# Feature transform moved to bf16 operands with weights split in three, plus a check of the inputs' low halves and a conditional fp32 second run

A Trainium2 kernel in raw Bass, reviewed for correctness before it was run.

## The reference

~~~python
import numpy as np
import jax
import jax.numpy as jnp
def _softmax(x, axis=-1):
    return jax.nn.softmax(x, axis=axis)
def _gelu(x):
    return jax.nn.gelu(x, approximate=True)
def _silu(x):
    return jax.nn.silu(x)
def _sigmoid(x):
    return jax.nn.sigmoid(x)
def _layernorm(x, axis=-1, eps=1e-05):
    m = jnp.mean(x, axis=axis, keepdims=True)
    v = jnp.var(x, axis=axis, keepdims=True)
    return (x - m) / jnp.sqrt(v + eps)
def _scatter_add(tgt, idx, src, axis=0):
    return tgt.at[idx].add(src)
def _segment_sum(src, seg, n):
    return jax.ops.segment_sum(src, seg, n)
kernel_name = 'mk_rec_standalone_d1_rec_r8_93072a'
def setup_inputs(seed: int=0):
    np.random.seed(seed)
    _w = jnp.asarray
    def _rec_inputs():
        import jax
        import jax.numpy as jnp
        _rk = jax.random.key(seed)
        r_us = jax.random.bernoulli(jax.random.fold_in(_rk, 1), 0.5044, (1024, 1)).astype(jnp.float32)
        r_them = jax.random.bernoulli(jax.random.fold_in(_rk, 2), 0.4956, (1024, 1)).astype(jnp.float32)
        r_w_in = jax.random.bernoulli(jax.random.fold_in(_rk, 3), 0.0007304, (1024, 5128)).astype(jnp.float32)
        r_b_in = jax.random.bernoulli(jax.random.fold_in(_rk, 4), 0.0007336, (1024, 5128)).astype(jnp.float32)
        return (r_us, r_them, r_w_in, r_b_in)
    r_us, r_them, r_w_in, r_b_in = _rec_inputs()
    def _L0_rec_setup():
        import jax, jax.numpy as jnp
        import numpy as np
        INPUTS = 5128
        L1, L2, L3 = (128, 32, 32)
        B = 512
        ACTIVE_P = 30.0 / INPUTS
        key = jax.random.key(seed)
        ks = jax.random.split(key, 10)
        us = jax.random.randint(ks[0], (B, 1), 0, 2).astype(jnp.float32)
        them = 1.0 - us
        def sparse_feats(k):
            k1, k2 = jax.random.split(k)
            mask = jax.random.bernoulli(k1, ACTIVE_P, (B, INPUTS))
            return mask.astype(jnp.float32)
        w_in = sparse_feats(ks[1])
        b_in = sparse_feats(ks[2])
        s = 0.02
        W_ft = jax.random.normal(ks[3], (INPUTS, L1), dtype=jnp.float32) * s
        b_ft = jax.random.normal(ks[4], (L1,), dtype=jnp.float32) * s
        W1 = jax.random.normal(ks[5], (2 * L1, L2), dtype=jnp.float32) * s
        b1 = jax.random.normal(ks[6], (L2,), dtype=jnp.float32) * s
        W2 = jax.random.normal(ks[7], (L2, L3), dtype=jnp.float32) * s
        b2 = jax.random.normal(ks[8], (L3,), dtype=jnp.float32) * s
        Wo = jax.random.normal(ks[9], (L3, 1), dtype=jnp.float32) * s
        bo = jnp.zeros((1,), dtype=jnp.float32)
        return {'us': us, 'them': them, 'w_in': w_in, 'b_in': b_in, 'W_ft': W_ft, 'b_ft': b_ft, 'W1': W1, 'b1': b1, 'W2': W2, 'b2': b2, 'Wo': Wo, 'bo': bo}
    _L0_rec_all = _L0_rec_setup()
    _L0_rec_in = {k: v for k, v in _L0_rec_all.items() if k in ('W_ft', 'b_ft', 'W1', 'b1', 'W2', 'b2', 'Wo', 'bo')}
    del _L0_rec_all
    return {'r_us': r_us, 'r_them': r_them, 'r_w_in': r_w_in, 'r_b_in': r_b_in, 'L0_rec_W_ft': _L0_rec_in['W_ft'], 'L0_rec_b_ft': _L0_rec_in['b_ft'], 'L0_rec_W1': _L0_rec_in['W1'], 'L0_rec_b1': _L0_rec_in['b1'], 'L0_rec_W2': _L0_rec_in['W2'], 'L0_rec_b2': _L0_rec_in['b2'], 'L0_rec_Wo': _L0_rec_in['Wo'], 'L0_rec_bo': _L0_rec_in['bo']}
def reference(r_us, r_them, r_w_in, r_b_in, L0_rec_W_ft, L0_rec_b_ft, L0_rec_W1, L0_rec_b1, L0_rec_W2, L0_rec_b2, L0_rec_Wo, L0_rec_bo):
    import jax
    import jax.numpy as jnp
    def _L0_rec_ref(us, them, w_in, b_in, W_ft, b_ft, W1, b1, W2, b2, Wo, bo):
        import jax, jax.numpy as jnp
        import numpy as np
        INPUTS = 5128
        L1, L2, L3 = (128, 32, 32)
        B = 512
        ACTIVE_P = 30.0 / INPUTS
        w = w_in @ W_ft + b_ft
        b = b_in @ W_ft + b_ft
        l0 = us * jnp.concatenate([w, b], axis=1) + them * jnp.concatenate([b, w], axis=1)
        l0 = jnp.clip(l0, 0.0, 1.0)
        l1 = jnp.clip(l0 @ W1 + b1, 0.0, 1.0)
        l2 = jnp.clip(l1 @ W2 + b2, 0.0, 1.0)
        return l2 @ Wo + bo
    y = _L0_rec_ref(r_us, r_them, r_w_in, r_b_in, L0_rec_W_ft, L0_rec_b_ft, L0_rec_W1, L0_rec_b1, L0_rec_W2, L0_rec_b2, L0_rec_Wo, L0_rec_bo)
    return y
_drawn_inputs = setup_inputs
def setup_inputs(seed=0):
    import zlib
    import numpy as np
    out = dict(_drawn_inputs(seed))
    spreads = {}
    factors = {}
    for name, (base, spread) in spreads.items():
        noise = np.random.default_rng([zlib.crc32(name.encode()), seed]).standard_normal(out[name].shape)
        drawn = base * np.exp(spread * noise) if base else spread * noise
        out[name] = jnp.asarray(drawn.astype(out[name].dtype))
    for name, factor in factors.items():
        out[name] = (out[name] * factor).astype(out[name].dtype)
    return out
~~~

## The kernel before

This version passed the check below.

~~~python
from contextlib import ExitStack
import concourse.bass as bass
from concourse import mybir
F32 = mybir.dt.float32
ALU = mybir.AluOpType
P = 128
ROWS = 1024
FEATS = 5128
L1, L2, L3 = 128, 32, 32
GROUPS = 4
GR = ROWS // GROUPS
GC = 2 * GR
T = 4
CHUNKS = FEATS // (P * T)
REM = FEATS - CHUNKS * T * P
def build(nc, x_main, x_rem, w_main, w_rem, b_ft, us, them, W1, b1, W2, b2, Wo, bo, out):
    with ExitStack() as ctx:
        def sb(name, shape, dt=F32):
            return ctx.enter_context(nc.sbuf_tensor(name, shape, dt))
        def sem(name):
            return ctx.enter_context(nc.semaphore(name))
        x_ring = sb("x_ring", [P, CHUNKS, T, GC])
        w_sb = sb("w_sb", [P, CHUNKS, T, L1])
        xr_sb = sb("xr_sb", [32, GROUPS, GC])
        wr_sb = sb("wr_sb", [32, L1])
        ut_row = sb("ut_row", [1, 2, ROWS])
        ones_row = sb("ones_row", [1, GR])
        ut = sb("ut", [P, 2, ROWS])
        w1_sb = sb("w1_sb", [P, 2, L2])
        b1_sb = sb("b1_sb", [1, L2])
        w2_sb = sb("w2_sb", [P, L3])
        wo_sb = sb("wo_sb", [P, 1])
        by_us = sb("by_us", [P, 2, GR])
        by_them = sb("by_them", [P, 2, GR])
        mixed = sb("mixed", [P, 2, GR])
        l0 = sb("l0", [P, 2, GR])
        l1 = sb("l1", [P, GR])
        l2 = sb("l2", [P, GR])
        y_sb = sb("y_sb", [1, ROWS])
        ft = ctx.enter_context(nc.psum_tensor("ft", [P, GROUPS, GC], F32))
        bc = ctx.enter_context(nc.psum_tensor("bc", [P, 4, 512], F32))
        h1, h2, hy = bc[0:L2, 0, 0:GR], bc[0:L3, 1, 0:GR], bc[0:1, 2, 0:GR]
        x_landed = [sem(f"x_landed{c}") for c in range(CHUNKS)]
        slot_used = [sem(f"slot_used{c}") for c in range(CHUNKS)]
        w_landed = [sem(f"w_landed{c}") for c in range(CHUNKS)]
        zero_filled = sem("zero_filled")
        rem_landed = sem("rem_landed")
        ut_landed = sem("ut_landed")
        head_landed = sem("head_landed")
        ones_set = sem("ones_set")
        ut_spread = sem("ut_spread")
        ut_copied = sem("ut_copied")
        ft_done = sem("ft_done")
        mix_step = sem("mix_step")
        l0_ready = sem("l0_ready")
        h1_done = sem("h1_done")
        l1_ready = sem("l1_ready")
        h2_done = sem("h2_done")
        l2_ready = sem("l2_ready")
        hy_done = sem("hy_done")
        y_ready = sem("y_ready")
        out_stored = sem("out_stored")
        block = ctx.enter_context(nc.Block())
        @block.sync
        def _(sp):
            for c in range(CHUNKS):
                sp.dma_start(w_sb[:, c], w_main[c]).then_inc(w_landed[c], 16)
                sp.dma_start(x_ring[:, c], x_main[0, c]).then_inc(x_landed[c], 16)
            with sp.Fori(1, GROUPS) as g:
                for c in range(CHUNKS):
                    sp.wait_ge(slot_used[c], g)
                    sp.dma_start(x_ring[:, c], x_main[g, c]).then_inc(x_landed[c], 16)
            sp.wait_ge(y_ready, GROUPS)
            sp.dma_start(out, y_sb[:, :]).then_inc(out_stored, 16)
            sp.wait_ge(out_stored, 16)
        @block.gpsimd
        def _(pool):
            nc.gpsimd.memset(xr_sb[:], 1.0).then_inc(zero_filled, 1)
            nc.gpsimd.memset(wr_sb[:], 0.0).then_inc(zero_filled, 1)
            nc.gpsimd.memset(w2_sb[:], 0.0).then_inc(zero_filled, 1)
            nc.gpsimd.memset(wo_sb[:], 0.0).then_inc(zero_filled, 1)
        @block.scalar
        def _(act):
            act.dma_start(ut_row[:, 0], us).then_inc(ut_landed, 16)
            act.dma_start(ut_row[:, 1], them).then_inc(ut_landed, 16)
            act.wait_ge(zero_filled, 4)
            act.dma_start(xr_sb[0:REM, :, :], x_rem).then_inc(rem_landed, 16)
            act.dma_start(wr_sb[0:REM, :], w_rem).then_inc(rem_landed, 16)
            act.dma_start(wr_sb[REM:REM + 1, :], b_ft).then_inc(rem_landed, 16)
            for dst, src in ((w1_sb[:], W1), (b1_sb[:], b1), (w2_sb[0:L2], W2), (w2_sb[L2:L2 + 1], b2),
                             (wo_sb[0:L3], Wo), (wo_sb[L3:L3 + 1], bo)):
                act.dma_start(dst, src).then_inc(head_landed, 16)
            for h in range(4):
                act.wait_ge(ut_spread, h + 1)
                nc.scalar.copy(ut[:, h // 2, 512 * (h % 2):512 * (h % 2) + 512], bc[:, h]).then_inc(ut_copied, 1)
        @block.tensor
        def _(pe):
            def transform(g, first):
                for c in range(CHUNKS):
                    if first:
                        pe.wait_ge(w_landed[c], 16)
                    pe.wait_ge(x_landed[c], 16 * (g + 1))
                    for t in range(T):
                        mm = nc.tensor.matmul(ft[:, g], w_sb[:, c, t], x_ring[:, c, t],
                                              start=(c == 0 and t == 0), stop=False)
                    mm.then_inc(slot_used[c], 1)
                    if not first:
                        if c == 2:
                            head_1(g - 1)
                        if c == 3:
                            head_2(g - 1)
                        if c == 4:
                            head_y(g - 1)
                if first:
                    pe.wait_ge(rem_landed, 48)
                nc.tensor.matmul(ft[:, g], wr_sb[:, :], xr_sb[:, g], start=False, stop=True).then_inc(ft_done, 1)
            def head_1(g):
                nc.tensor.matmul(h1, b1_sb[:, :], ones_row[:, :], start=True, stop=False)
                pe.wait_ge(l0_ready, g + 1)
                nc.tensor.matmul(h1, w1_sb[:, 0], l0[:, 0], start=False, stop=False)
                nc.tensor.matmul(h1, w1_sb[:, 1], l0[:, 1], start=False, stop=True).then_inc(h1_done, 1)
            def head_2(g):
                pe.wait_ge(l1_ready, g + 1)
                nc.tensor.matmul(h2, w2_sb[:, :], l1[:, :], start=True, stop=True).then_inc(h2_done, 1)
            def head_y(g):
                pe.wait_ge(l2_ready, g + 1)
                nc.tensor.matmul(hy, wo_sb[:, :], l2[:, :], start=True, stop=True).then_inc(hy_done, 1)
            pe.wait_ge(ones_set, 1)
            pe.wait_ge(ut_landed, 32)
            for h in range(4):
                nc.tensor.matmul(bc[:, h], ones_row[:, 0:P], ut_row[:, h // 2, 512 * (h % 2):512 * (h % 2) + 512],
                                 start=True, stop=True).then_inc(ut_spread, 1)
            transform(0, True)
            pe.wait_ge(head_landed, 96)
            pe.wait_ge(ut_copied, 4)
            with pe.Fori(1, GROUPS) as g:
                transform(g, False)
            head_1(GROUPS - 1)
            head_2(GROUPS - 1)
            head_y(GROUPS - 1)
        @block.vector
        def _(dve):
            nc.vector.memset(ones_row[:], 1.0).then_inc(ones_set, 1)
            nc.vector.memset(l1[:], 1.0).then_inc(ones_set, 1)
            nc.vector.memset(l2[:], 1.0).then_inc(ones_set, 1)
            dve.wait_ge(ones_set, 3)
            dve.wait_ge(ut_copied, 4)
            with dve.Fori(0, GROUPS) as g:
                u = ut[:, 0:1, bass.ts(g, GR)].to_broadcast([P, 2, GR])
                t = ut[:, 1:2, bass.ts(g, GR)].to_broadcast([P, 2, GR])
                acc = ft[:, g].rearrange("p (s r) -> p s r", s=2)
                dve.wait_ge(ft_done, g + 1)
                nc.vector.tensor_tensor(by_us[:], acc, u, ALU.mult).then_inc(mix_step, 1)
                nc.vector.tensor_tensor(by_them[:], acc, t, ALU.mult).then_inc(mix_step, 1)
                dve.wait_ge(mix_step, 4 * g + 2)
                nc.vector.tensor_tensor(mixed[:, 0], by_us[:, 0], by_them[:, 1], ALU.add).then_inc(mix_step, 1)
                nc.vector.tensor_tensor(mixed[:, 1], by_us[:, 1], by_them[:, 0], ALU.add).then_inc(mix_step, 1)
                dve.wait_ge(mix_step, 4 * g + 4)
                nc.vector.tensor_scalar(l0[:], mixed[:], 0.0, 1.0, ALU.max, ALU.min).then_inc(l0_ready, 1)
                dve.wait_ge(h1_done, g + 1)
                nc.vector.tensor_scalar(l1[0:L2, :], h1, 0.0, 1.0, ALU.max, ALU.min).then_inc(l1_ready, 1)
                dve.wait_ge(h2_done, g + 1)
                nc.vector.tensor_scalar(l2[0:L3, :], h2, 0.0, 1.0, ALU.max, ALU.min).then_inc(l2_ready, 1)
                dve.wait_ge(hy_done, g + 1)
                nc.vector.tensor_copy(y_sb[:, bass.ts(g, GR)], hy).then_inc(y_ready, 1)
def kernel(r_us, r_them, r_w_in, r_b_in, L0_rec_W_ft, L0_rec_b_ft, L0_rec_W1, L0_rec_b1, L0_rec_W2, L0_rec_b2,
           L0_rec_Wo, L0_rec_bo):
    import numpy as np
    import concourse.bacc as bacc
    from concourse.bass_utils import run_bass_kernel_spmd
    flat = CHUNKS * T * P
    both = np.stack([np.asarray(r_w_in), np.asarray(r_b_in)])
    w_ft = np.asarray(L0_rec_W_ft)
    main = both[:, :, :flat].reshape(2, GROUPS, GR, CHUNKS, T, P).transpose(1, 3, 5, 4, 0, 2)
    rem = both[:, :, flat:].reshape(2, GROUPS, GR, REM).transpose(3, 1, 0, 2)
    arrays = {
        "x_main": main.reshape(GROUPS, CHUNKS, P, T, GC),
        "x_rem": rem.reshape(REM, GROUPS, GC),
        "w_main": w_ft[:flat].reshape(CHUNKS, T, P, L1).transpose(0, 2, 1, 3),
        "w_rem": w_ft[flat:],
        "b_ft": np.asarray(L0_rec_b_ft).reshape(1, L1),
        "us": np.asarray(r_us).reshape(1, ROWS),
        "them": np.asarray(r_them).reshape(1, ROWS),
        "W1": np.asarray(L0_rec_W1).reshape(2, L1, L2).transpose(1, 0, 2),
        "b1": np.asarray(L0_rec_b1).reshape(1, L2),
        "W2": np.asarray(L0_rec_W2),
        "b2": np.asarray(L0_rec_b2).reshape(1, L3),
        "Wo": np.asarray(L0_rec_Wo),
        "bo": np.asarray(L0_rec_bo).reshape(1, 1),
    }
    arrays = {name: np.ascontiguousarray(a) for name, a in arrays.items()}
    nc = bacc.Bacc("TRN2", target_bir_lowering=False, num_devices=1)
    args = [nc.dram_tensor(name, a.shape, mybir.dt.from_np(a.dtype), kind="ExternalInput").ap()
            for name, a in arrays.items()]
    out = nc.dram_tensor("out", (1, ROWS), F32, kind="ExternalOutput").ap()
    build(nc, *args, out)
    got = run_bass_kernel_spmd(nc, [arrays], core_ids=[0]).results[0]["out"]
    return got.reshape(ROWS, 1)
~~~

## The change

The large feature matmul runs on bf16 operands instead of fp32. Each weight is cut into three bf16 parts that sum to it exactly, and the inputs are read through their upper 16 bits, which is exact for 0/1 data. ScalarE sums the lower 16 bits of every input tile, and those sums are reduced to one flag, `redo`. If any low half is nonzero, all engines that matter repeat the four groups with the original fp32 matmuls and store the output again.

~~~diff
--- before.py
+++ after.py
@@ -1,8 +1,13 @@
 from contextlib import ExitStack
 import concourse.bass as bass
 from concourse import mybir
 F32 = mybir.dt.float32
+BF16 = mybir.dt.bfloat16
+U16 = mybir.dt.uint16
+I32 = mybir.dt.int32
+ACT = mybir.ActivationFunctionType
+AX_X = mybir.AxisListType.X
 ALU = mybir.AluOpType
 P = 128
 ROWS = 1024
 FEATS = 5128
@@ -12,18 +17,34 @@
 GC = 2 * GR
 T = 4
 CHUNKS = FEATS // (P * T)
 REM = FEATS - CHUNKS * T * P
+PART = 32
+PARTS = 3
+MAX_PASSES = 2 * GROUPS
+def upper(ap):
+    return ap.bitcast(BF16)[..., 1::2]
+def lower(ap):
+    return ap.bitcast(U16)[..., 0::2]
 def build(nc, x_main, x_rem, w_main, w_rem, b_ft, us, them, W1, b1, W2, b2, Wo, bo, out):
     with ExitStack() as ctx:
         def sb(name, shape, dt=F32):
             return ctx.enter_context(nc.sbuf_tensor(name, shape, dt))
         def sem(name):
             return ctx.enter_context(nc.semaphore(name))
         x_ring = sb("x_ring", [P, CHUNKS, T, GC])
         w_sb = sb("w_sb", [P, CHUNKS, T, L1])
-        xr_sb = sb("xr_sb", [32, GROUPS, GC])
-        wr_sb = sb("wr_sb", [32, L1])
+        w_rest = sb("w_rest", [P, CHUNKS, T, L1])
+        w_low = sb("w_low", [P, CHUNKS, T, L1], BF16)
+        xr_sb = sb("xr_sb", [PARTS * PART, GROUPS, GC])
+        wr_sb = sb("wr_sb", [PARTS * PART, L1])
+        wr_rest = sb("wr_rest", [PARTS * PART, L1])
+        wr_parts = sb("wr_parts", [PARTS * PART, L1], BF16)
+        low_sums = sb("low_sums", [P, GROUPS * CHUNKS + 1])
+        low_copy = sb("low_copy", [P, T, GC], BF16)
+        low_max = sb("low_max", [P, 1])
+        ones_col = sb("ones_col", [P, 1])
+        redo = sb("redo", [1, 1], I32)
         ut_row = sb("ut_row", [1, 2, ROWS])
         ones_row = sb("ones_row", [1, GR])
         ut = sb("ut", [P, 2, ROWS])
         w1_sb = sb("w1_sb", [P, 2, L2])
@@ -39,11 +60,16 @@
         y_sb = sb("y_sb", [1, ROWS])
         ft = ctx.enter_context(nc.psum_tensor("ft", [P, GROUPS, GC], F32))
         bc = ctx.enter_context(nc.psum_tensor("bc", [P, 4, 512], F32))
         h1, h2, hy = bc[0:L2, 0, 0:GR], bc[0:L3, 1, 0:GR], bc[0:1, 2, 0:GR]
+        low_total = bc[0:1, 3, 0:1]
         x_landed = [sem(f"x_landed{c}") for c in range(CHUNKS)]
         slot_used = [sem(f"slot_used{c}") for c in range(CHUNKS)]
         w_landed = [sem(f"w_landed{c}") for c in range(CHUNKS)]
+        x_checked = [sem(f"x_checked{c}") for c in range(CHUNKS)]
+        w_rested = sem("w_rested")
+        w_split = sem("w_split")
+        wr_step = sem("wr_step")
         zero_filled = sem("zero_filled")
         rem_landed = sem("rem_landed")
         ut_landed = sem("ut_landed")
         head_landed = sem("head_landed")
@@ -59,8 +85,12 @@
         l2_ready = sem("l2_ready")
         hy_done = sem("hy_done")
         y_ready = sem("y_ready")
         out_stored = sem("out_stored")
+        rem_checked = sem("rem_checked")
+        low_maxed = sem("low_maxed")
+        low_totalled = sem("low_totalled")
+        redo_known = sem("redo_known")
         block = ctx.enter_context(nc.Block())
         @block.sync
         def _(sp):
             for c in range(CHUNKS):
@@ -68,12 +98,22 @@
                 sp.dma_start(x_ring[:, c], x_main[0, c]).then_inc(x_landed[c], 16)
             with sp.Fori(1, GROUPS) as g:
                 for c in range(CHUNKS):
                     sp.wait_ge(slot_used[c], g)
+                    sp.wait_ge(x_checked[c], g)
                     sp.dma_start(x_ring[:, c], x_main[g, c]).then_inc(x_landed[c], 16)
             sp.wait_ge(y_ready, GROUPS)
             sp.dma_start(out, y_sb[:, :]).then_inc(out_stored, 16)
             sp.wait_ge(out_stored, 16)
+            sp.wait_ge(redo_known, 1)
+            with sp.If(sp.value_load(redo[:, :], min_val=0, max_val=1) != 0):
+                with sp.Fori(GROUPS, MAX_PASSES) as r:
+                    for c in range(CHUNKS):
+                        sp.wait_ge(slot_used[c], r)
+                        sp.dma_start(x_ring[:, c], x_main[r - GROUPS, c]).then_inc(x_landed[c], 16)
+                sp.wait_ge(y_ready, MAX_PASSES)
+                sp.dma_start(out, y_sb[:, :]).then_inc(out_stored, 16)
+                sp.wait_ge(out_stored, 32)
         @block.gpsimd
         def _(pool):
             nc.gpsimd.memset(xr_sb[:], 1.0).then_inc(zero_filled, 1)
             nc.gpsimd.memset(wr_sb[:], 0.0).then_inc(zero_filled, 1)
@@ -83,27 +123,46 @@
         def _(act):
             act.dma_start(ut_row[:, 0], us).then_inc(ut_landed, 16)
             act.dma_start(ut_row[:, 1], them).then_inc(ut_landed, 16)
             act.wait_ge(zero_filled, 4)
-            act.dma_start(xr_sb[0:REM, :, :], x_rem).then_inc(rem_landed, 16)
-            act.dma_start(wr_sb[0:REM, :], w_rem).then_inc(rem_landed, 16)
-            act.dma_start(wr_sb[REM:REM + 1, :], b_ft).then_inc(rem_landed, 16)
+            for k in range(0, PARTS * PART, PART):
+                act.dma_start(xr_sb[k:k + REM, :, :], x_rem).then_inc(rem_landed, 16)
+                act.dma_start(wr_sb[k:k + REM, :], w_rem).then_inc(rem_landed, 16)
+                act.dma_start(wr_sb[k + REM:k + REM + 1, :], b_ft).then_inc(rem_landed, 16)
             for dst, src in ((w1_sb[:], W1), (b1_sb[:], b1), (w2_sb[0:L2], W2), (w2_sb[L2:L2 + 1], b2),
                              (wo_sb[0:L3], Wo), (wo_sb[L3:L3 + 1], bo)):
                 act.dma_start(dst, src).then_inc(head_landed, 16)
             for h in range(4):
                 act.wait_ge(ut_spread, h + 1)
                 nc.scalar.copy(ut[:, h // 2, 512 * (h % 2):512 * (h % 2) + 512], bc[:, h]).then_inc(ut_copied, 1)
+            def sum_low(g, c):
+                act.wait_ge(x_landed[c], 16 * (g + 1))
+                nc.scalar.activation(low_copy[:], lower(x_ring[:, c]), ACT.Copy,
+                                     accum_out=low_sums[:, bass.ds(g * CHUNKS + c, 1)]).then_inc(x_checked[c], 1)
+            with act.Fori(0, GROUPS) as g:
+                for c in range(CHUNKS):
+                    sum_low(g, c)
+            act.wait_ge(rem_landed, 16 * 3 * PARTS)
+            act.wait_ge(ones_set, 4)
+            nc.scalar.activation(low_copy[0:REM], lower(xr_sb[0:REM]), ACT.Copy,
+                                 accum_out=low_sums[0:REM, GROUPS * CHUNKS:]).then_inc(rem_checked, 1)
         @block.tensor
         def _(pe):
             def transform(g, first):
                 for c in range(CHUNKS):
                     if first:
                         pe.wait_ge(w_landed[c], 16)
                     pe.wait_ge(x_landed[c], 16 * (g + 1))
                     for t in range(T):
-                        mm = nc.tensor.matmul(ft[:, g], w_sb[:, c, t], x_ring[:, c, t],
-                                              start=(c == 0 and t == 0), stop=False)
+                        nc.tensor.matmul(ft[:, g], upper(w_sb[:, c, t]), upper(x_ring[:, c, t]),
+                                         start=(c == 0 and t == 0), stop=False)
+                    if first:
+                        pe.wait_ge(w_split, c + 1)
+                    for t in range(T):
+                        nc.tensor.matmul(ft[:, g], upper(w_rest[:, c, t]), upper(x_ring[:, c, t]),
+                                         start=False, stop=False)
+                        mm = nc.tensor.matmul(ft[:, g], w_low[:, c, t], upper(x_ring[:, c, t]),
+                                              start=False, stop=False)
                     mm.then_inc(slot_used[c], 1)
                     if not first:
                         if c == 2:
                             head_1(g - 1)
@@ -111,10 +170,21 @@
                             head_2(g - 1)
                         if c == 4:
                             head_y(g - 1)
                 if first:
-                    pe.wait_ge(rem_landed, 48)
-                nc.tensor.matmul(ft[:, g], wr_sb[:, :], xr_sb[:, g], start=False, stop=True).then_inc(ft_done, 1)
+                    pe.wait_ge(rem_landed, 16 * 3 * PARTS)
+                    pe.wait_ge(wr_step, 5)
+                nc.tensor.matmul(ft[:, g], wr_parts[:, :], upper(xr_sb[:, g]), start=False,
+                                 stop=True).then_inc(ft_done, 1)
+            def transform_general(r, g):
+                for c in range(CHUNKS):
+                    pe.wait_ge(x_landed[c], 16 * (r + 1))
+                    for t in range(T):
+                        mm = nc.tensor.matmul(ft[:, g], w_sb[:, c, t], x_ring[:, c, t],
+                                              start=(c == 0 and t == 0), stop=False)
+                    mm.then_inc(slot_used[c], 1)
+                nc.tensor.matmul(ft[:, g], wr_sb[0:PART, :], xr_sb[0:PART, g], start=False,
+                                 stop=True).then_inc(ft_done, 1)
             def head_1(g):
                 nc.tensor.matmul(h1, b1_sb[:, :], ones_row[:, :], start=True, stop=False)
                 pe.wait_ge(l0_ready, g + 1)
                 nc.tensor.matmul(h1, w1_sb[:, 0], l0[:, 0], start=False, stop=False)
@@ -137,33 +207,72 @@
                 transform(g, False)
             head_1(GROUPS - 1)
             head_2(GROUPS - 1)
             head_y(GROUPS - 1)
+            pe.wait_ge(low_maxed, 1)
+            nc.tensor.matmul(low_total, low_max[:, :], ones_col[:, :], start=True, stop=True).then_inc(low_totalled, 1)
+            pe.wait_ge(redo_known, 1)
+            with pe.If(pe.value_load(redo[:, :], min_val=0, max_val=1) != 0):
+                with pe.Fori(GROUPS, MAX_PASSES) as r:
+                    transform_general(r, r - GROUPS)
+                    head_1(r)
+                    head_2(r)
+                    head_y(r)
         @block.vector
         def _(dve):
             nc.vector.memset(ones_row[:], 1.0).then_inc(ones_set, 1)
             nc.vector.memset(l1[:], 1.0).then_inc(ones_set, 1)
             nc.vector.memset(l2[:], 1.0).then_inc(ones_set, 1)
-            dve.wait_ge(ones_set, 3)
-            dve.wait_ge(ut_copied, 4)
-            with dve.Fori(0, GROUPS) as g:
+            for c in range(CHUNKS):
+                dve.wait_ge(w_landed[c], 16)
+                nc.vector.tensor_tensor(w_rest[:, c], w_sb[:, c], upper(w_sb[:, c]), ALU.subtract).then_inc(w_rested, 1)
+                dve.wait_ge(w_rested, c + 1)
+                nc.vector.tensor_tensor(w_low[:, c], w_rest[:, c], upper(w_rest[:, c]), ALU.subtract).then_inc(w_split, 1)
+            dve.wait_ge(rem_landed, 16 * 3 * PARTS)
+            nc.vector.tensor_tensor(wr_rest[:], wr_sb[:], upper(wr_sb[:, :]), ALU.subtract).then_inc(wr_step, 1)
+            dve.wait_ge(wr_step, 1)
+            nc.vector.tensor_copy(wr_parts[0:PART], upper(wr_sb[0:PART])).then_inc(wr_step, 1)
+            nc.vector.tensor_copy(wr_parts[PART:2 * PART], upper(wr_rest[PART:2 * PART])).then_inc(wr_step, 1)
+            nc.vector.tensor_tensor(wr_parts[2 * PART:], wr_rest[2 * PART:], upper(wr_rest[2 * PART:]),
+                                    ALU.subtract).then_inc(wr_step, 1)
+            nc.vector.memset(low_sums[:, GROUPS * CHUNKS:], 0.0).then_inc(ones_set, 1)
+            nc.vector.memset(ones_col[:], 1.0).then_inc(wr_step, 1)
+            def mix(r, g):
                 u = ut[:, 0:1, bass.ts(g, GR)].to_broadcast([P, 2, GR])
                 t = ut[:, 1:2, bass.ts(g, GR)].to_broadcast([P, 2, GR])
                 acc = ft[:, g].rearrange("p (s r) -> p s r", s=2)
-                dve.wait_ge(ft_done, g + 1)
+                dve.wait_ge(ft_done, r + 1)
                 nc.vector.tensor_tensor(by_us[:], acc, u, ALU.mult).then_inc(mix_step, 1)
                 nc.vector.tensor_tensor(by_them[:], acc, t, ALU.mult).then_inc(mix_step, 1)
-                dve.wait_ge(mix_step, 4 * g + 2)
+                dve.wait_ge(mix_step, 4 * r + 2)
                 nc.vector.tensor_tensor(mixed[:, 0], by_us[:, 0], by_them[:, 1], ALU.add).then_inc(mix_step, 1)
                 nc.vector.tensor_tensor(mixed[:, 1], by_us[:, 1], by_them[:, 0], ALU.add).then_inc(mix_step, 1)
-                dve.wait_ge(mix_step, 4 * g + 4)
+                dve.wait_ge(mix_step, 4 * r + 4)
                 nc.vector.tensor_scalar(l0[:], mixed[:], 0.0, 1.0, ALU.max, ALU.min).then_inc(l0_ready, 1)
-                dve.wait_ge(h1_done, g + 1)
+            def clip_head(r, g):
+                dve.wait_ge(h1_done, r + 1)
                 nc.vector.tensor_scalar(l1[0:L2, :], h1, 0.0, 1.0, ALU.max, ALU.min).then_inc(l1_ready, 1)
-                dve.wait_ge(h2_done, g + 1)
+                dve.wait_ge(h2_done, r + 1)
                 nc.vector.tensor_scalar(l2[0:L3, :], h2, 0.0, 1.0, ALU.max, ALU.min).then_inc(l2_ready, 1)
-                dve.wait_ge(hy_done, g + 1)
+                dve.wait_ge(hy_done, r + 1)
                 nc.vector.tensor_copy(y_sb[:, bass.ts(g, GR)], hy).then_inc(y_ready, 1)
+            dve.wait_ge(ones_set, 4)
+            dve.wait_ge(ut_copied, 4)
+            with dve.Fori(0, GROUPS) as g:
+                mix(g, g)
+                clip_head(g, g)
+            for c in range(CHUNKS):
+                dve.wait_ge(x_checked[c], GROUPS)
+            dve.wait_ge(rem_checked, 1)
+            nc.vector.tensor_reduce(low_max[:], low_sums[:], AX_X, ALU.max).then_inc(low_maxed, 1)
+            dve.wait_ge(low_totalled, 1)
+            nc.vector.tensor_scalar(redo[:], low_total, 1.0, None, ALU.min).then_inc(redo_known, 1)
+            dve.wait_ge(redo_known, 1)
+            dve.wait_ge(out_stored, 16)
+            with dve.If(dve.value_load(redo[:, :], min_val=0, max_val=1) != 0):
+                with dve.Fori(GROUPS, MAX_PASSES) as r:
+                    mix(r, r - GROUPS)
+                    clip_head(r, r - GROUPS)
 def kernel(r_us, r_them, r_w_in, r_b_in, L0_rec_W_ft, L0_rec_b_ft, L0_rec_W1, L0_rec_b1, L0_rec_W2, L0_rec_b2,
            L0_rec_Wo, L0_rec_bo):
     import numpy as np
     import concourse.bacc as bacc
~~~

## The check

The check is the build for the chip, then a run in the instruction-level simulator with its race detector on. The run must end, and the outputs must be finite and agree with the reference within bounds. The ways it can end:

A. it passes
B. a data race: two accesses to the same memory (SBUF, PSUM or DRAM) that nothing orders, a PSUM bank conflict among them
C. a semaphore race: a wait that different increments can meet, or an increment or clear that is not ordered with a wait and can change what the wait sees
D. deadlock or hang: instructions wait on each other for ever, whether the build finds the cycle, the simulator stops, or the run times out
E. NaN or inf turns up in an output or on the way
F. wrong values: finite, but they differ from the reference by more than the check allows
G. a read of memory that was never written or still holds another tile's data, or an access out of bounds
H. the build refuses the kernel: no space, an operand or instruction that the hardware rules do not allow, or a check of the builder such as low-precision accumulation
I. the chip stops the program with an error

## The review, before the run

**Unordered accesses (most doubtful).** Every `sum_low` writes all of `low_copy`, and nothing reads it.
- In group 0, chunks c and c+1 are separated only by `act.wait_ge(x_landed[c], 16 * (g + 1))`. That wait depends on a load and not on the preceding activation.
- In later groups, `x_checked[c] >= g` orders an activation behind the previous trip's same chunk, but not behind its immediate neighbour.
- This is write-after-write on one in-order engine. The Trainium skill's PSUM page calls the ScalarE queue strict FIFO. The same-engine hazard it documents for VectorE is read-after-write, so this should be accepted unless the detector ignores program order.

The other reuse is ordered:
- `x_ring[:, c]` is read by PE and ACT. SP waits on both `slot_used[c]` and `x_checked[c]` at g before reloading.
- `w_rest` and `w_low`: DVE waits `w_rested` c+1 before the second subtract, and PE waits `w_split` c+1. That covers `w_rest` as well.
- `wr_rest` is followed by `dve.wait_ge(wr_step, 1)`. `wr_step` gets exactly five increments, and PE waits for 5, which also covers `ones_col`.
- `low_sums` column 40: DVE memset, then `ones_set` 4, then the ACT write, then `rem_checked`, then the DVE reduce. Columns 0 to 39 are covered by `x_checked[c] >= GROUPS`.
- `redo`: PE, SP and DVE each wait `redo_known` before `value_load`.
- `low_total` uses `bc` bank 3. Its earlier reader, the ACT copy, was closed by `ut_copied` 4. PE writes it after `low_maxed`, and DVE reads it after `low_totalled`.

**Semaphore counts.**
- `rem_landed` receives nine DMAs of 16, which is 144 = `16 * 3 * PARTS`. All three waiters ask for the full total.
- `ones_set` has four increments, all from DVE in order.
- `head_landed` is 96 and `zero_filled` is 4, as before.
- `x_landed[c]` cannot run ahead of ACT or PE in the first four passes, because SP needs both consumers first.

**Deadlock.**
- DVE now splits weights before mixing. It needs only `w_landed`, then `rem_landed`.
- ACT issues the remainder loads after Pool's memsets, before any dependence on PE. ACT's `ut_spread` waits need only DVE's first memset and its own loads.
- PE's `w_split` and `wr_step` waits therefore resolve.
- At the end the chain is `low_maxed`, `low_totalled`, `redo_known`. SP stores y before waiting on `redo_known`, so DVE's `out_stored` wait is met.

**Repeat branch.** Every generated input is 0 or 1, and fp32 1.0 is 0x3F800000. All low halves are zero, so `redo` is 0 and the branch is skipped. Its counts are consistent anyway: `x_landed` 16·(r+1), `slot_used` r, and `ft_done`/`mix_step` in r.

**Numerics.** Truncation leaves at most 16 significant bits after the first part and at most 8 after the second, so `w_low` is exact in bf16. Each product is 0 or a weight part, accumulated in fp32. The remainder stacks the three parts at partitions 0, 32 and 64. Padding rows have zero weight against 1.0, and the bias row sits at REM in each block.

**Uninitialised reads.** `xr_sb` and `wr_sb` are memset over all 96 rows before the loads. `wr_parts`, `low_sums` and `low_max` are fully written. The low halves are read as uint16, so no bit pattern becomes NaN.

**Space and operands.**
- SBUF use is about 179,000 bytes per partition, against roughly 208 KiB usable on the skill's SBUF page. PSUM uses all eight banks.
- Odd 2-byte starts from `[..., 1::2]` are element-aligned, which the same page allows.
- DVE pairs start in the same quadrant.
- `low_copy[0:REM]` and `xr_sb[0:REM]` are both [8, 4, 512].

**Builder forms not proved by the old code.** Among these are `upper(xr_sb[:, g])` with a loop-variable index under a size-changing bitcast, `accum_out` at a register offset, and `If` on a loaded value. Each looks regular, but a refusal or a wrongly scaled offset would show here.

The place that deserves the least trust is the shared `low_copy`, followed by the dynamic bitcast.

Chances: A 64%, B 15%, C 2%, D 2%, E 1%, F 4%, G 2%, H 9%, I 1%.

Forecast: A.

## The result

The version failed with a data race.

~~~text
RaceCondition: Single-core race (core 0)
WRITE(low_copy) without proper synchronization with prior op WRITE(low_copy) which is Activation instruction #22, but this WRITE is only synchronized with Activation instructions through #0.
Prior Instruction I-287 : ACT Activation out=[dt.bfloat16@low_copy_set:[[2048, 128], [1, 2048]], dt.float32@low_sums_set:R[Activation_tmp_285][[41, 128], [1, 1]]] in=[dt.uint16@x_ring_set:[[40960, 128], [2, 2048]], 0, 1, 0] func=ActivationFunctionType.Copy  update:S[x_checked0]++1
Current Instruction I-295 : ACT Activation out=[dt.bfloat16@low_copy_set:[[2048, 128], [1, 2048]], dt.float32@low_sums_set:R[Activation_tmp_293][[41, 128], [1, 1]]] in=[dt.uint16@x_ring_set+4096:[[40960, 128], [2, 2048]], 0, 1, 0] func=ActivationFunctionType.Copy  update:S[x_checked1]++1
~~~

## The repair

A later version passed the same check. Against the failing version:

~~~diff
--- before.py
+++ after.py
@@ -40,7 +40,7 @@
         wr_rest = sb("wr_rest", [PARTS * PART, L1])
         wr_parts = sb("wr_parts", [PARTS * PART, L1], BF16)
         low_sums = sb("low_sums", [P, GROUPS * CHUNKS + 1])
-        low_copy = sb("low_copy", [P, T, GC], BF16)
+        low_copy = sb("low_copy", [P, 2, T, GC], BF16)
         low_max = sb("low_max", [P, 1])
         ones_col = sb("ones_col", [P, 1])
         redo = sb("redo", [1, 1], I32)
@@ -134,16 +134,23 @@
             for h in range(4):
                 act.wait_ge(ut_spread, h + 1)
                 nc.scalar.copy(ut[:, h // 2, 512 * (h % 2):512 * (h % 2) + 512], bc[:, h]).then_inc(ut_copied, 1)
-            def sum_low(g, c):
+            def sum_low(g, c, first):
                 act.wait_ge(x_landed[c], 16 * (g + 1))
-                nc.scalar.activation(low_copy[:], lower(x_ring[:, c]), ACT.Copy,
+                if c >= 2:
+                    act.wait_ge(x_checked[c - 2], g + 1)
+                elif not first:
+                    act.wait_ge(x_checked[c - 2], g)
+                nc.scalar.activation(low_copy[:, c % 2], lower(x_ring[:, c]), ACT.Copy,
                                      accum_out=low_sums[:, bass.ds(g * CHUNKS + c, 1)]).then_inc(x_checked[c], 1)
-            with act.Fori(0, GROUPS) as g:
+            for c in range(CHUNKS):
+                sum_low(0, c, True)
+            with act.Fori(1, GROUPS) as g:
                 for c in range(CHUNKS):
-                    sum_low(g, c)
+                    sum_low(g, c, False)
             act.wait_ge(rem_landed, 16 * 3 * PARTS)
             act.wait_ge(ones_set, 4)
-            nc.scalar.activation(low_copy[0:REM], lower(xr_sb[0:REM]), ACT.Copy,
+            act.wait_ge(x_checked[CHUNKS - 2], GROUPS)
+            nc.scalar.activation(low_copy[0:REM, 0], lower(xr_sb[0:REM]), ACT.Copy,
                                  accum_out=low_sums[0:REM, GROUPS * CHUNKS:]).then_inc(rem_checked, 1)
         @block.tensor
         def _(pe):
~~~

## Which parts matter

Each of these was run through the same check:

- only the part of the repair at lines 43 to 43 (from `low_copy = sb("low_copy", [P, T, GC], BF16)`) of the failing version: was refused by the build ("AssertionError: activation free size mismatch: AP[0] has 4096 elements per partition, AP[1] has 2048 elements per partition /   line 305, in kernel: build(nc, *args, out) /   line 122, in build: @block.scalar")
- only the part of the repair at lines 137 to 146 (from `def sum_low(g, c):`) of the failing version: was refused by the build ("AssertionError: activation free size mismatch: AP[0] has 512 elements per partition, AP[1] has 2048 elements per partition /   line 312, in kernel: build(nc, *args, out) /   line 122, in build: @block.scalar")

## Why

The fault is the scratch output of the new low-half check. `sum_low` gives every activation the same destination, `low_copy[:]`, which fills the whole tensor. Between one call and the next on ScalarE stands only `act.wait_ge(x_landed[c], 16 * (g + 1))`.

That wait concerns an input load. Each activation does signal its end with `.then_inc(x_checked[c], 1)`. Only SP (before a reload) and DVE (at the end) wait on that semaphore; ScalarE never does.

The message names two instructions. I-287 reads `x_ring` at offset 0 and updates `x_checked0`, so it is the call for chunk 0. I-295 reads at +4096 and updates `x_checked1`. A chunk is T·GC = 4·512 = 2048 fp32 words, or 4096 uint16 elements, so this is chunk 1. Both write all 2048 elements of `low_copy` on 128 partitions.

In group 0, SP issues `sp.dma_start(x_ring[:, c], x_main[0, c])` with no wait in front of it. The arrival of chunk 1 therefore says nothing about the end of the activation for chunk 0. "Only synchronized with Activation instructions through #0" fits that. In later groups the reload of chunk 1 waits for `x_checked[1]` to reach g, which should carry some ACT completions along. The message itself names no trip.

By the same reading, the remainder activation on `low_copy[0:REM]` was also unordered. It waits only for `rem_landed` and `ones_set`, and neither covers an earlier activation. The check stopped before it, so this was not run.

The repair does two things. `low_copy` gets two halves, chosen by `c % 2`, and each write waits for the previous writer of its half:
- For c ≥ 2, `act.wait_ge(x_checked[c - 2], g + 1)` covers this trip's call two chunks back.
- For c = 0 and 1 in later groups, the index is negative. With CHUNKS = 10 it selects `x_checked[8]` and `x_checked[9]`, the previous trip's last writers of halves 0 and 1, awaited at g.
- The remainder writes half 0 behind `act.wait_ge(x_checked[CHUNKS - 2], GROUPS)`, which is chunk 8 of the last group.

The waits impose a real completion order, so they do not merely hide the pair from the checker. The data they order, however, is read by no instruction.

The runs of parts do not tell the halves from the waits. The tensor line alone was refused because `low_copy[:]` then has 4096 elements against 2048. The `sum_low` block alone was refused because `low_copy[:, c % 2]` then indexes T and leaves 512 against 2048.

From the message, the waits are what matters. Two halves without waits would leave chunks 0 and 2 unordered (not run). The halves let neighbouring activations stay in flight together.

A smaller repair would keep one `low_copy` and wait for the preceding call's `x_checked` before each activation, and for `x_checked[CHUNKS - 1]` at GROUPS before the remainder (not run). Whether peeling group 0 out of the `Fori` is needed is not settled. It lets c = 0 and 1 go without a wait, which a wait for 0 would also have done in effect.

The bf16 splits, the remainder stacking, `low_sums`, `redo` and the conditional branches have nothing to do with the fault. They are unchanged in the version that passed.

## On a chip

As far as the code shows, only the checker has grounds to object: `low_copy` appears in the code solely as an activation's output, and the sums that are used go to a separate `low_sums` column each, so no result depends on which write lands last. This rests on the code; how two overlapping ScalarE writes to the same bytes behave on the chip is not shown.

## The review in hindsight

The review found the exact pair: "In group 0, chunks c and c+1 are separated only by `act.wait_ge(x_landed[c], 16 * (g + 1))`." It put the place first, named it as least trusted and gave B 15%, but forecast A.

The step that went wrong is "so this should be accepted unless the detector ignores program order". It rested on the strict FIFO of the ScalarE queue and on the documented hazard being read-after-write. That page gives the order of ScalarE's queue and does not say that ScalarE's writes complete in that order. The FIFO was taken to order the writes as well, and the detector's view was left as an open condition with no evidence given for it.

The code held that evidence. DVE waits on its own increments, as in `dve.wait_ge(w_rested, c + 1)` and `dve.wait_ge(mix_step, 4 * r + 2)`. Those protect reads, but the rewrites follow the same habit. In the loop that passed before, `by_us`, `by_them` and `mixed` are rewritten only after a `mix_step` wait that covers the earlier write. `l0`, `l1` and `l2` are rewritten only after `h1_done`, `h2_done` and `hy_done`.

So, PE's accumulating matmuls aside, the passing kernel gave no example of an accepted unordered rewrite by one engine, and `low_copy` was the only buffer that needed one. The review's own list of ordered reuse shows that contrast.

Its closing of the remaining suspicions agrees with the repaired version, which kept those lines and passed. The repeat branch, which 0/1 inputs skip, is not tested by that pass.

## What to carry to other kernels

When an instruction is added for its accumulator alone, treat its discarded main output as a real buffer and find the wait that covers the previous write to it. In hand-synchronised code under this race detector, program order on ScalarE did not order two writes to the same bytes, though PE's accumulating matmuls were accepted; look for a wait, direct or through another engine, that covers the earlier write, or an explicit drain. When buffers are rotated, check that each write waits for the last writer of its own half and for that half's readers, if any, the loop's wrap-around and any write after the loop included.
